# A change to a kernel

A Trainium2 kernel in raw Bass. Each change is traced through the code before it is run; then its result is given, and at the end why.

## The inputs

From the reference program:

~~~python
kernel_name = 'mk_gps_d1_gnn_r8_0a5db4'
~~~

The reference program's inputs, by name, type and shape:

~~~text
x: float32 [1250, 1024]
src: int32 [40000]
dst: int32 [40000]
L0_gnn_W_self0: float32 [1024, 1024]
L0_gnn_W_neigh0: float32 [1024, 1024]
L0_gnn_b0: float32 [1024]
L0_gnn_W_self1: float32 [1024, 1024]
L0_gnn_W_neigh1: float32 [1024, 1024]
L0_gnn_b1: float32 [1024]
L0_mix_Wq: float32 [1024, 1024]
L0_mix_Wk: float32 [1024, 1024]
L0_mix_Wv: float32 [1024, 1024]
L0_mix_proj: float32 [1024, 256]
L0_ffn_Wq: float32 [4, 1024, 1024]
L0_ffn_bq: float32 [4, 1024]
L0_ffn_Wk: float32 [4, 1024, 1024]
L0_ffn_bk: float32 [4, 1024]
L0_ffn_Wv: float32 [4, 1024, 1024]
L0_ffn_bv: float32 [4, 1024]
L0_ffn_Wg1: float32 [1024, 128]
L0_ffn_bg1: float32 [128]
L0_ffn_Wg2: float32 [128, 4]
L0_ffn_bg2: float32 [4]
L0_ffn_Wo: float32 [1024, 1024]
L0_ffn_bo: float32 [1024]
~~~

## The kernel

This version passes the check below. Parts that the changes do not touch are left out, as marked.

~~~python
import concourse.bass as bass
from concourse import mybir
from contextlib import ExitStack
class Count:
    def __init__(self):
        self.n, self.turn, self.per = 0, None, 0
    def add(self):
        self.n += 1
        return self.n if self.turn is None else self.turn * self.per + self.n
    def enter(self, turn, per):
        self.turn, self.per, self.start = turn, per, self.n
    def leave(self, turns):
        assert self.n - self.start == self.per, (self.n - self.start, self.per)
# ... lines 14 to 20 stand in the diff
    u32 = mybir.dt.uint32
    ALU, ACT, AX = mybir.AluOpType, mybir.ActivationFunctionType, mybir.AxisListType
    ds = bass.ds
    R, D = x.shape
    T = 125
    NT = R // T
    KB = D // 128
# ... lines 28 to 32 left out
    PF_ = proj.shape[1]
    PB = PF_ // 128
    DW = 32
    NW = -(-R // DW)
    AW = NW * DW
    KW = NT * DW
    NE = fWq.shape[0]
    H, HD = 16, 64
    WQ = 256
# ... lines 42 to 47 stand in the diff
    assert R == NT * T and E == ET * T and ET == NG * GE and NW % 2 == 0
    ctx = ExitStack()
    with ctx:
        def sb(name, shape, dt=f32):
            return ctx.enter_context(nc.sbuf_tensor(name, shape, dt))
        def sem(name):
            return ctx.enter_context(nc.semaphore(name))
        ident = sb("ident", [128, 128])
        ones = sb("ones", [128, 128])
        onesr = sb("onesr", [128, 2], f32r)
        b0c = sb("b0c", [128, KB])
        deginvB = sb("deginvB", [128, R])
        deginv = sb("deginv", [T, NT])
        degmax = sb("degmax", [1, 2])
        slow = sb("slow", [1, 1], i32)
        st6 = sb("st6", [T, 2, 6])
# ... lines 64 to 70 stand in the diff
        gidx = sb("gidx", [1, 8], u32)
        gidxf = sb("gidxf", [1, 8])
        hid = sb("hid", [128, 1])
# ... lines 74 to 81 stand in the diff
        arena = sb("arena", [128, ARENA // 4])
        def at(name, shape, dt, offset):
            return nc.alloc_sbuf_tensor_at(name, shape, dt, offset=base_at + offset)
        XTh = at("XTh", [128, KB, R], f32r, 0)
        XTl = at("XTl", [128, KB, R], f32r, 40000)
        o = 80000
        Wst = at("Wst", [128, 2, KB // 2, WQ], f32, o)
        o += 8192
        Wh = [at(f"Wh{i}", [128, KB, WQ], f32r, o + 8192 * i) for i in range(2)]
        Wl = [at(f"Wl{i}", [128, KB, WQ], f32r, o + 16384 + 8192 * i) for i in range(2)]
        o += 32768
        G0 = o
# ... lines 94 to 139 left out
        ot2 = [at(f"ot2{c}", [128, 4, CM], f32, G0 + 16384 + 6720 * c) for c in range(2)]
# ... lines 141 to 147 left out
        b2 = at("b2", [T, 2, D], f32, G0 + 10048)
        x2s = at("x2s", [T, 2, D], f32, G0 + 18240)
        x2n = at("x2n", [T, 2, D], f32, G0 + 26432)
        V0 = G0 + 40960
        y1h = at("y1h", [T, NT, D], f32r, V0)
        wg1 = at("wg1", [128, KB, 128], f32, G0 + 34816)
        wg2 = at("wg2", [128, NE], f32, G0 + 38912)
        bgr = at("bgr", [1, 8], f32, G0 + 38944)
# ... lines 156 to 169 stand in the diff
        ps = ctx.enter_context(nc.psum_tensor("ps", [128, 8 * 512], f32))
        def bank(i, p=128, n=512, c=0):
            return ps[0:p, 512 * i + c:512 * i + c + n]
# ... lines 173 to 179 stand in the diff
        for name, m in zip(names, tiles):
            N[name], HI[name], STORED[name] = n, h, st
            n += m
# ... lines 183 to 189 stand in the diff
        SIZE = dict(zip(names, tiles))
        def slot_free(ph, u, i):
            k = ORDER.index(ph)
            before = 0 if k == 0 else N[ORDER[k - 1]] + SIZE[ORDER[k - 1]] * (3 + u) // 4
            same = N[ph] + SIZE[ph] * (1 + u) // 4
            if isinstance(i, int):
# ... lines 196 to 213 left out
        s_acc = sem("s_acc")
        s_hi = sem("s_hi")
        s_done = sem("s_done")
        s_st = [sem(f"s_st{k}") for k in range(4)]
        s_dve = sem("s_dve")
# ... lines 219 to 237 left out
        s_T = sem("s_T")
        s_Thi = sem("s_Thi")
        s_Tlo = sem("s_Tlo")
# ... lines 241 to 262 left out
        s_b2 = [sem(f"s_b2{k}") for k in range(2)]
        s_x2 = [sem(f"s_x2{k}") for k in range(2)]
        s_x2n = sem("s_x2n")
        s_pool = sem("s_pool")
# ... lines 267 to 281 stand in the diff
        xt = x.rearrange("(t p) c -> t p c", p=T)
        def wait_apart(eng, sem_, value):
            eng.wait_ge(sem_, value)
            if not isinstance(value, int):
                eng.sem_inc(s_passed, 1)
        @block.sync
        def _(sp):
            for k in range(4):
                sp.sem_inc(s_st[k], 16)
# ... lines 291 to 299 left out
            sp.wait_ge(s_acc, N["KV"])
# ... lines 301 to 311 left out
            def store_cols(ph, outs, tb, per_quarter_blocks=2):
                with sp.Fori(0, 2) as i:
                    for j in range(12):
                        u, b, c = j // 6, j // 3 % 2, j % 3
                        c0, cn = CH[c]
                        slot = (N[ph] + j) % 4
                        sp.wait_ge(s_done, i * 12 + (4 + N[ph] + j + 1))
                        for o_, t_ in zip(outs, tb):
                            dst_ = o_[ds(i * 512 + (2 * u + b) * 128, 128), c0:c0 + cn]
                            sp.dma_start(dst_, t_[:, slot, 0:cn]).then_inc(s_st[slot], 16)
            def store_rows(ph, outs, tb):
                with sp.Fori(0, 2) as i:
                    for j in range(2 * NT):
                        u, t = j // NT, j % NT
                        slot = (N[ph] + j) % 4
                        sp.wait_ge(s_done, i * (2 * NT) + (4 + N[ph] + j + 1))
                        for o_, t_ in zip(outs, tb):
                            sp.dma_start(o_[t * T:(t + 1) * T, ds(i * 512 + u * WQ, WQ)], t_[0:T, slot, 0:WQ])\
                              .then_inc(s_st[slot], 16)
            def stored(ph_next):
                for k in range(4):
                    sp.wait_ge(s_st[k], STORED[ph_next])
# ... lines 334 to 368 left out
            for t in range(NT + 1):
                if t < NT:
                    if t >= 2:
                        sp.wait_ge(s_acc, N["X2"] + 2 * (t - 1))
                    sp.dma_start(adt[t % 2][:, :, :].bitcast(f32), adv[:, :, t * T:(t + 1) * T])\
                      .then_inc(s_at[t % 2], 16)
                    if t >= 2:
                        sp.wait_ge(s_done, 4 + N["X2"] + 2 * (t - 1))
                    sp.dma_start(b2[:, t % 2, :], base[t * T:(t + 1) * T, :]).then_inc(s_b2[t % 2], 16)
                if t >= 1:
                    sp.wait_ge(s_done, 4 + N["X2"] + 2 * t)
                    sp.dma_start(x2d[(t - 1) * T:t * T, :], x2s[:, (t - 1) % 2, :]).then_inc(s_x2[(t - 1) % 2], 16)
# ... lines 381 to 385 left out
                        sp.dma_start(bg1c[:, :], bg1.rearrange("(p a) -> p a", a=1)).then_inc(s_gw, 16)
            sp.wait_ge(s_acc, N["Q"])
            for k_, b_ in enumerate((fbq, fbk, fbv)):
# ... lines 389 to 409 stand in the diff
                sp.wait_ge(s_st[k], ST_END)
            sp.wait_ge(s_x2[0], 16 * (NT // 2))
            sp.wait_ge(s_x2[1], 16 * (NT // 2))
# ... lines 413 to 418 stand in the diff
            g.affine_select(out=ident[:, :], in_=ident[:, :], compare_op=ALU.not_equal, fill=1.0,
                            base=0, pattern=[[-1, 128]], channel_multiplier=1).then_inc(s_const, 1)
            imp = dict(allow_small_or_imprecise_dtypes=True)
            g.iota(iot[:, :], pattern=[[1, KW]], base=0, channel_multiplier=0, **imp).then_inc(s_const, 1)
            g.iota(tk[:, :], pattern=[[KW, NW]], base=0, channel_multiplier=0, **imp).then_inc(s_const, 1)
            g.iota(iotw[:, :], pattern=[[1, NW]], base=0, channel_multiplier=0, **imp).then_inc(s_const, 1)
            g.iota(iot4[:, :], pattern=[[1, NE]], base=0, channel_multiplier=0, **imp).then_inc(s_const, 1)
            g.iota(pcol[:, 0:1], pattern=[[0, 1]], base=NG, channel_multiplier=-1, **imp).then_inc(s_const, 1)
            g.iota(pcol[:, 1:2], pattern=[[0, 1]], base=1, channel_multiplier=1, **imp).then_inc(s_const, 1)
# ... lines 428 to 433 left out
            def cols_(i, u):
                c0 = i * 512 + u * WQ
# ... lines 436 to 480 left out
            g.wait_ge(s_gate, 1)
# ... lines 482 to 490 left out
            for q in range(12):
                for kh in range(2):
                    g.wait_ge(s_comb, 2 * q + kh + 1)
                    if kh == 0:
                        g.wait_ge(s_acc, slot_free("QKV"[q // 4], q % 2, q % 4 // 2))
                    gp[0] += 1
                    split_half(wst2[:, kh, 0, :, :], q % 2, kh, gp[0])
# ... lines 498 to 508 stand in the diff
                act.wait_ge(s_act, own.add())
            def highs(ph, loops, per, dst_of, bias_of=None, p=128, cols=None, slots=0, uses=0, after=None):
                with act.Fori(0, loops) as i:
                    for j in range(per):
                        slot = (N[ph] + j) % 4
                        n_ = cols(j)
                        wait_apart(act, s_acc, i * per + (N[ph] + j + 1))
                        if uses:
                            wait_apart(act, s_st[slot], i * (uses * per // 4) + (STORED[ph] + uses * (j // 4)))
                        b_ = bias_of(i, j) if bias_of else 0.0
                        act.activation(dst_of(i, j).bitcast(f32r) if uses else dst_of(i, j), bank(slot, p, n_),
                                       ACT.Identity if bias_of else ACT.Copy, bias=b_).then_inc(s_hi, 1)
                        if after:
                            after(i, j)
# ... lines 523 to 526 left out
            def transposed_hi(t, m):
                for b in range(2):
                    act.wait_ge(s_T, m(b))
                    act.copy(XTh[:, 4 * b:4 * b + 4, t], bank(4 + b, 128, 4 * T).rearrange("p (k n) -> p k n", n=T))\
                       .then_inc(s_Thi, 1)
# ... lines 532 to 568 left out
            for j in range(PB * 3):
                c0, cn = CH[j % 3]
# ... lines 571 to 593 left out
            with act.Fori(0, 2) as i:
                for j in range(12):
                    slot, cn = (N["S0"] + j) % 4, CH[j % 3][1]
                    wait_apart(act, s_acc, i * 12 + (N["S0"] + j + 1))
                    wait_apart(act, s_st[slot], i * 48 + (STORED["S0"] + 16 * (j // 4)))
                    act.copy(ot1[0][:, slot, 0:cn], bank(slot, 128, cn)).then_inc(s_done, 1)
                    window_out(act.snap(i * 12 + (2 * len(WIN_Y0) + j)), j % 2)
            for m in range(3 * KB):
                c0, cn = CH[m % 3]
                act.wait_ge(s_zt, m + 1)
                act.copy(XTh[:, m // 3, c0:c0 + cn], zt[:, m % 2, 0:cn]).then_inc(s_hh, 1)
            act.wait_ge(s_adj, 16)
            highs("Y1", 2, 2 * NT, lambda i, j: ot2[0][0:T, (N["Y1"] + j) % 4, 0:WQ], p=T, cols=lambda j: WQ, uses=32)
            with act.Fori(0, 2) as i:
                for j in range(2 * NT):
                    slot, u, t = (N["S1"] + j) % 4, j // NT, j % NT
                    act.wait_ge(s_done, i * (2 * NT) + (N["S1"] + j + 1))
                    act.dma_start(bs[:, slot, :], base[t * T:(t + 1) * T, ds(i * 512 + u * WQ, WQ)])\
                       .then_inc(s_bs[slot], 16)
            for t in range(NT):
                transposed_hi(slice(t * T, (t + 1) * T), lambda b: 2 * (NT + t) + b + 1)
            act.wait_ge(s_gmm, 1)
            act.wait_ge(s_gw, 16 * 4)
            act.activation(hid[:, :], bank(6, 128, 1), ACT.Relu, bias=bg1c[:, 0:1]).then_inc(s_ghid, 1)
            act.wait_ge(s_pool, 2)
            act.activation(gate[:, 33:34], gate[:, 32:33], ACT.Exp).then_inc(s_ghid, 1)
            for k in range(2):
# ... lines 621 to 642 stand in the diff
                    act.wait_ge(s_done, i * (2 * NT) + (N["O"] + j + 1))
                    act.dma_start(x2r[:, slot, :], x2d[t * T:(t + 1) * T, ds(i * 512 + u * WQ, WQ)])\
                       .then_inc(s_x2r[slot], 16)
        @block.vector
# ... lines 647 to 653 stand in the diff
                dve.wait_ge(s_dve, own.add())
            def flat(a):
                return a.rearrange("p a n -> p (a n)")
# ... lines 657 to 661 left out
            v_.tensor_copy(sf, raw[:, 0, :]).then_inc(s_dve, 1); own.add()
            v_.tensor_copy(df, raw[:, 1, :]).then_inc(s_dve, 1); own.add()
# ... lines 664 to 668 left out
            v_.scalar_tensor_tensor(slf, bf_, -float(T), sf, ALU.mult, ALU.add).then_inc(s_idx, 1)
            order(v_.scalar_tensor_tensor(kf, bf_, float(DW), df, ALU.mult, ALU.add))
            v_.scalar_tensor_tensor(kf, hf, float(KW - DW), kf, ALU.mult, ALU.add).then_inc(s_idx, 1)
# ... lines 672 to 715 left out
            def lows(ph, loops, per, hi_of, lo_of, bias_of=None, p=128, cols=None, before=None, own=None,
                     own_per=0):
                with dve.Fori(0, loops) as i:
                    if own:
                        own.enter(i, own_per)
                    for j in range(per):
                        if before:
                            before(i, j)
                        slot = (N[ph] + j) % 4
# ... lines 725 to 733 left out
            def normalise(src_, dst_, done, keep=None):
                for c in range(2):
                    v_.bn_stats(st6[:, c, :], src_[:, 512 * c:512 * c + 512]).then_inc(s_dve, 1)
                    last = own.add()
# ... lines 738 to 754 left out
            def transposed_lo(t, m, sums=None):
                for b in range(2):
                    dve.wait_ge(s_Thi, m(b))
                    a = bank(4 + b, 128, 4 * T).rearrange("p (k n) -> p k n", n=T)
                    if sums is not None:
                        v_.tensor_reduce(pooled[:, sums, 4 * b:4 * b + 4], a, AX.X, ALU.add).then_inc(s_dve, 1)
                        own.add()
                    v_.tensor_sub(XTl[:, 4 * b:4 * b + 4, t], a, XTh[:, 4 * b:4 * b + 4, t].bitcast(f32))\
                      .then_inc(s_Tlo, 1)
# ... lines 764 to 807 left out
            for j in range(PB * 3):
                c0, cn = CH[j % 3]
# ... lines 810 to 821 left out
                    v_.tensor_sub(kvl[:, b, j * WQ:(j + 1) * WQ], bank((N["KV"] + m) % 4, 128, WQ),
                                  kvh[:, b, j * WQ:(j + 1) * WQ].bitcast(f32)).then_inc(s_done, 1)
# ... lines 824 to 856 left out
            for m in range(3 * KB):
                c0, cn = CH[m % 3]
# ... lines 859 to 868 left out
            with dve.Fori(0, 2) as i:
                for j in range(2 * NT):
                    slot = (N["S1"] + j) % 4
# ... lines 872 to 892 left out
            dve.wait_ge(s_dve, own.n)
            order(v_.tensor_reduce(pool8[:, :], pooled[:, :, :].rearrange("p t k -> p k t"), AX.X, ALU.add))
            v_.tensor_scalar(pool8[:, :], pool8[:, :], 1.0 / R, None, ALU.mult).then_inc(s_pool, 1)
# ... lines 896 to 904 left out
            order(v_.tensor_scalar(gate[:, 34:35], gate[:, 33:34], 1.0, None, ALU.add))
            order(v_.reciprocal(gate[:, 40:41], gate[:, 34:35]))
            order(v_.tensor_mul(gate[:, 41:42], gate[:, 33:34], gate[:, 40:41]))
            for e in range(2):
                order(v_.tensor_scalar(gate[:, 44 + 4 * e:48 + 4 * e], iot4[:, :], gidxf[:, e:e + 1],
                                       gate[:, 40 + e:41 + e], ALU.is_equal, ALU.mult))
            v_.tensor_add(gate[:, 52:56], gate[:, 44:48], gate[:, 48:52]).then_inc(s_pool, 1)
            dve.wait_ge(s_gmm, 3)
# ... lines 913 to 921 stand in the diff
                order(v_.tensor_scalar(sa, sa, wsel[:, 0:1], None, ALU.mult))
                v_.scalar_tensor_tensor(sa, sb_, wsel[:, 1:2], sa, ALU.mult, ALU.add).then_inc(s_comb, 1)
            dve.wait_ge(s_gate, 1)
            for kh in range(2):
                combine(0, kh, 0)
            for a, ph in enumerate(("Q", "K")):
                def next_quarter(i, j):
                    if j % 6 in (1, 2):
# ... lines 930 to 984 stand in the diff
                for j in range(2 * NT):
                    slot, u, t = (N["O"] + j) % 4, j // NT, j % NT
                    dve.wait_ge(s_acc, i * (2 * NT) + (N["O"] + j + 1))
                    dve.wait_ge(s_x2r[slot], i * 80 + 16 * (j // 4 + 1))
                    dve.wait_ge(s_st[slot], i * 80 + (STORED["O"] + 16 * (j // 4)))
                    order(v_.tensor_add(ot[:, slot, :], bank(slot, T, WQ), x2r[:, slot, :]))
                    v_.tensor_add(ot[:, slot, :], ot[:, slot, :], boB[:, ds(i * 512 + u * WQ, WQ)]).then_inc(s_done, 1)
            own.leave(2)
# ... lines 993 to 998 stand in the diff
                mm(dst_, ah, bh, start=start, stop=False)
                mm(dst_, ah, bl, start=False, stop=False)
                return mm(dst_, al, bh, start=False, stop=stop)
            def wait_weights(i, ph, u):
                pe.wait_ge(s_wready, i * 4 + (2 * (WRDY[ph] + u + 1) + 2))
            def weights_stationary(ph, bh, bl, chunks, after=None):
                per = 4 * len(chunks)
                with pe.Fori(0, 2) as i:
                    for u in range(2):
                        wait_weights(i, ph, u)
                        for b in range(2):
                            for c, (c0, cn) in enumerate(chunks):
                                j = (2 * u + b) * len(chunks) + c
                                slot = (N[ph] + j) % 4
                                pe.wait_ge(s_done, i * per + (N[ph] + j + 1))
# ... lines 1014 to 1017 left out
                                ins.then_inc(s_acc, 1)
                                if after:
                                    after(i, j)
            def weights_moving(ph, ah, al, rows, count, after=None):
                per = 2 * count
                with pe.Fori(0, 2) as i:
                    for u in range(2):
                        wait_weights(i, ph, u)
                        for t in range(count):
                            j = u * count + t
                            slot = (N[ph] + j) % 4
# ... lines 1029 to 1066 left out
            def transposes(src_, sem_):
                for b in range(2):
                    for k in range(4):
                        c0 = (4 * b + k) * 128
                        ins = tr(bank(4 + b, 128, T, k * T), src_[:, c0:c0 + 128], ident[0:T, 0:T])
                    ins.then_inc(sem_, 1)
# ... lines 1073 to 1091 left out
            for t in range(1, NT + 2):
# ... lines 1093 to 1100 left out
                if t >= 2:
# ... lines 1102 to 1104 left out
                    for k in range(KB):
                        dst_ = bank(k // 2, 128, PF_, PF_ * (k % 2))
# ... lines 1107 to 1118 left out
            for j in range(PB * 3):
                n_ = N["QP"] + j
                c0, cn = CH[j % 3]
# ... lines 1122 to 1131 left out
            for j in range(4):
                pe.wait_ge(s_wv, 16 * (j + 1))
                for b in range(4):
                    if j:
                        pe.wait_ge(s_wtlo, 4 * (j - 1) + b + 1)
                    for k in range(2):
                        for e in range(2):
                            c0 = (2 * b + k) * 128
# ... lines 1140 to 1152 left out
            for t in range(NT):
                rows = slice(t * T, (t + 1) * T)
# ... lines 1155 to 1210 left out
            def aggregate_rows(fast):
                for t in range(NT + 1):
                    if t < NT:
                        pe.wait_ge(s_at[t % 2], 16 * (t // 2 + 1))
                        for c in range(2):
                            n_ = N["X2"] + 2 * t + c
                            cols = slice(512 * c, 512 * c + 512)
# ... lines 1218 to 1221 left out
                            ins.then_inc(s_acc, 1)
                    if t:
                        pe.wait_ge(s_x2n, t)
                        if t > 1:
                            pe.wait_ge(s_Tlo, 2 * (NT + t - 1))
# ... lines 1227 to 1233 left out
            for k in range(KB):
                ins = mm(bank(6, 128, 1), wg1[:, k, :], pool8[:, k:k + 1], start=k == 0, stop=k == KB - 1)
            ins.then_inc(s_gmm, 1)
            pe.wait_ge(s_ghid, 1)
            mm(bank(7, 1, NE), hid[:, :], wg2[:, :], start=True, stop=True).then_inc(s_gmm, 1)
            pe.wait_ge(s_pool, 3)
            mm(bank(6, NE, 128), gate[:, 52:56], ones[0:1, :], start=True, stop=True)
            mm(bank(7, 128, 2), ones[0:1, :], gate[:, 40:42], start=True, stop=True).then_inc(s_gmm, 1)
# ... lines 1242 to 1250 stand in the diff
            pe.wait_ge(s_gate, 2)
# ... lines 1252 to 1309 stand in the diff
        'L0_ffn_bk', 'L0_ffn_Wv', 'L0_ffn_bv', 'L0_ffn_Wg1', 'L0_ffn_bg1', 'L0_ffn_Wg2', 'L0_ffn_bg2', 'L0_ffn_Wo',
        'L0_ffn_bo']
# ... lines 1312 to 1318 stand in the diff
    import concourse.bacc as _bacc
    from concourse import mybir as _mybir
    from concourse.bass_utils import run_bass_kernel_spmd as _run
# ... lines 1322 to 1336 left out
~~~

## The check

Each version is built for the chip and then run in the instruction-level simulator with its race detector on. The run must end, and the outputs must be finite and agree with the reference within bounds. A version can fail by a data race, a semaphore race, a deadlock, NaN or inf, wrong values, a read of memory that it has not written, or a refusal by the build. The simulator fills memory that was never written with NaN and refuses most reads of bytes that still belong to an earlier tile. The race detector takes semaphore waits and drains, with what follows from them, as order. Queue order serves between TensorE's matmuls and transposes, except in the row-tile case below; on another engine it does not order a compute instruction's write after an earlier compute instruction's read, whatever the distance. It also counts as data races, when nothing orders them, two engines on one PSUM bank and 32-partition quadrant, reads included; two matmuls from different row tiles of one tiling mode into one bank and quadrant; and two Pool instructions in which different Q7 cores both read or both write the same 16 partitions, the cores being counted from each operand's start partition. A wait on an engine's compute instruction covers its earlier compute instructions. Most reads of SBUF or PSUM bytes last written under another tensor's name are refused, padding included.

## Change 1, to the kernel above

~~~diff
--- before.py
+++ after.py
@@ -14,7 +14,7 @@
         self.turn, self.n = None, self.start + self.per * turns
 def gps_layer_kernel(nc, x, src, dst, W_self0, W_neigh0, b0, W_self1, W_neigh1, b1,
                      mWq, mWk, mWv, proj, fWq, fbq, fWk, fbk, fWv, fbv, Wg1, bg1, Wg2, bg2,
-                     Wo, bo, out, adj, base, y0hi, y0lo, s0T, y1hi, y1lo, x2d, qhi, qlo, khi, klo,
+                     Wo, bo, out, adj, base, y0hi, y0lo, s0T, y1hi, y1lo, x2d, qhi, qlo, khi, klo, vhi, vlo,
                      degrow):
     f32, f32r = mybir.dt.float32, mybir.dt.float32r
     bf16, f16, i32 = mybir.dt.bfloat16, mybir.dt.float16, mybir.dt.int32
@@ -42,6 +42,10 @@
     NQ = D // WQ
     CH = [(0, 418), (418, 416), (834, 416)]
     CM = CH[0][1]
+    HB = 4
+    UN = 3 * NT
+    LAG = 3
+    MG = [(0, 4), (4, 8), (8, NT)]
     SCH = [(0, 512), (512, 512), (1024, R - 1024)]
     SCALE = 0.125
     FAST_MAX = 4096.0
@@ -64,7 +68,7 @@
         mv = sb("mv", [T, 8])
         stat = sb("stat", [T, NT, 2])
         zcol = sb("zcol", [T, 2])
-        qkb = sb("qkb", [128, 2 * KB])
+        qkvb = sb("qkvb", [128, 3 * KB])
         pooled = sb("pooled", [128, NT, KB])
         pool8 = sb("pool8", [128, KB])
         gate = sb("gate", [1, 64])
@@ -74,8 +78,7 @@
         wsel = sb("wsel", [128, 2])
         w4 = sb("w4", [NE, 128])
         iot4 = sb("iot4", [1, NE])
-        att_m = sb("att_m", [T, 2, 4])
-        att_r = sb("att_r", [T, 2, 2])
+        att_m = sb("att_m", [T, 2])
         ARENA = 203136
         base_at = nc.sbuf_base
         base_at += -base_at % 32
@@ -156,14 +159,19 @@
         bg1c = at("bg1c", [128, 1], f32, G0 + 38976)
         wst2 = at("wst2", [128, 2, 2, KB // 2, WQ], f32, G0)
         b3 = at("b3", [NE, 3, D], f32, V0)
-        bvB = at("bvB", [T, D], f32, G0 + 30720)
-        v = at("v", [T, NT, D], f32, V0)
-        QS = [at(f"QS{i}", [128, R], f32r, 5024 * i) for i in range(2)]
-        KH = [at(f"KH{i}", [128, R], f32r, 10048 + 5024 * i) for i in range(2)]
-        KL = [at(f"KL{i}", [128, R], f32r, 20096 + 5024 * i) for i in range(2)]
-        Pt = [at(f"Pt{i}", [T, R], f32, 30144 + 5024 * i) for i in range(2)]
-        PT = [at(f"PT{i}", [T, NT, T], f32, 40192 + 5024 * i) for i in range(2)]
-        ao = at("ao", [T, NT, D], f32, G0)
+        QK0 = [80000, 80000 + 20096, G0, G0 + 20096]
+        KH = [at(f"KH{i}", [128, R], f32r, QK0[i]) for i in range(HB)]
+        QS = [at(f"QS{i}", [128, R], f32r, QK0[i] + 5024) for i in range(HB)]
+        KM = [at(f"KM{i}", [HD + 2, R], f32r, QK0[i] + 10048) for i in range(HB)]
+        QM = [at(f"QM{i}", [HD + 2, R], f32r, QK0[i] + 15072) for i in range(HB)]
+        VS = [at(f"VS{i}", [T, NT, 2 * HD], f32r, V0 + 5120 * i) for i in range(2)]
+        VL = [at(f"VL{i}", [T, NT, HD], f32r, V0 + 10240 + 2560 * i) for i in range(2)]
+        EX = [at(f"EX{i}", [T, CM], f32, V0 + 15360 + 1696 * i) for i in range(3)]
+        EH = [at(f"EH{i}", [T, CM], f32r, V0 + 20448 + 1696 * i) for i in range(4)]
+        EL = [at(f"EL{i}", [T, CM], f32r, V0 + 27232 + 1696 * i) for i in range(4)]
+        RB = at("RB", [HD, CM], f32, V0 + 34016)
+        OB = [at(f"OB{i}", [128, CM], f32, V0 + 35712 + 1696 * i) for i in range(2)]
+        MB = at("MB", [T, 2, HD + 2], f32r, V0 + 39104)
         x2r = at("x2r", [T, 4, WQ], f32, V0)
         ot = at("ot", [T, 4, WQ], f32, V0 + 4096)
         boB = at("boB", [T, D], f32, V0 + 8192)
@@ -173,7 +181,7 @@
         names = ["Mq", "Mk", "GT", "QP", "KV", "NUM", "Y0", "S0", "HT", "Y1", "S1", "X2", "Q", "K", "V", "O"]
         tiles = [KB, KB, 4, PB * 3, 4 * PB, 2 * NT, 4 * NT, 3 * KB, 3 * KB, 4 * NT, 4 * NT, 2 * NT, 3 * KB, 3 * KB,
                  4 * NT, 4 * NT]
-        split = {"Mq", "Mk", "GT", "KV", "Y0", "Y1", "Q", "K"}
+        split = {"Mq", "Mk", "GT", "KV", "Y0", "Y1", "Q", "K", "V"}
         N, HI, STORED = {}, {}, {}
         n = h = 0
         st = 16
@@ -183,7 +191,7 @@
             h += m if name in split else 0
             if name in ("S0", "S1", "O"):
                 st += 16 * (m // 4)
-            if name in ("Y0", "Y1", "Q", "K"):
+            if name in ("Y0", "Y1", "Q", "K", "V"):
                 st += 32 * (m // 4)
         END, ST_END = n, st
         ORDER = ["Mq", "Mk", "KV", "Y0", "S0", "Y1", "S1", "Q", "K", "V", "O"]
@@ -267,15 +275,22 @@
         s_gmm = sem("s_gmm")
         s_ghid = sem("s_ghid")
         s_gate = sem("s_gate")
-        s_qk = [sem(f"s_qk{k}") for k in range(2)]
+        s_qk = [sem(f"s_qk{k}") for k in range(HB)]
+        s_v = [sem(f"s_v{k}") for k in range(2)]
+        s_fill = sem("s_fill")
         s_s = sem("s_s")
         s_mx = sem("s_mx")
-        s_exp = sem("s_exp")
-        s_pt = sem("s_pt")
-        s_ta = sem("s_ta")
-        s_tb = sem("s_tb")
+        s_mb = sem("s_mb")
+        s_mt = sem("s_mt")
+        s_mr = sem("s_mr")
+        s_sc = sem("s_sc")
+        s_eh = sem("s_eh")
+        s_ex = sem("s_ex")
+        s_el = [sem("s_el0"), sem("s_el1"), sem("s_el2")]
         s_pv = sem("s_pv")
-        s_ev = sem("s_ev")
+        s_ob = sem("s_ob")
+        s_ao = sem("s_ao")
+        s_aol = sem("s_aol")
         s_x2r = [sem(f"s_x2r{k}") for k in range(4)]
         s_bo = sem("s_bo")
         block = ctx.enter_context(nc.Block())
@@ -389,21 +404,32 @@
                 sp.dma_start(b3[:, k_, :], b_).then_inc(s_eb, 16)
             store_cols("Q", [qhi, qlo], ot2)
             store_cols("K", [khi, klo], ot2)
+            store_rows("V", [vhi, vlo], ot2)
             stored("V")
-            def head_stacks(hh, slot):
-                for d_, a_, b_ in ((QS, qhi, qlo), (KH, khi, khi), (KL, klo, klo)):
-                    sp.dma_start(d_[slot][0:HD, :].bitcast(f32), a_[ds(hh, HD), :] if not isinstance(hh, int)
-                                 else a_[hh:hh + HD, :]).then_inc(s_qk[slot], 16)
-                    sp.dma_start(d_[slot][HD:128, :].bitcast(f32), b_[ds(hh, HD), :] if not isinstance(hh, int)
-                                 else b_[hh:hh + HD, :]).then_inc(s_qk[slot], 16)
+            def load_qk(h):
+                k, rows = h % HB, slice(h * HD, (h + 1) * HD)
+                for d_, a_ in ((KH[k][0:HD], khi), (KH[k][HD:128], khi), (QS[k][0:HD], qhi), (QS[k][HD:128], qlo),
+                               (KM[k][0:HD], klo), (QM[k][0:HD], qhi)):
+                    sp.dma_start(d_.bitcast(f32), a_[rows, :]).then_inc(s_qk[k], 16)
+            def load_v(h):
+                k, cols = h % 2, slice(h * HD, (h + 1) * HD)
+                for d_, a_ in ((VS[k][:, :, 0:HD], vhi), (VL[k][:, :, :], vlo)):
+                    sp.dma_start(d_.bitcast(f32), a_.rearrange("(s p) c -> p s c", p=T)[:, :, cols])\
+                      .then_inc(s_v[k], 16)
             sp.wait_ge(s_acc, N["O"])
-            head_stacks(0, 0)
-            head_stacks(HD, 1)
-            with sp.Fori(0, H // 2 - 1) as i:
-                for u in range(2):
-                    sp.wait_ge(s_s, i * (2 * NT) + NT * (u + 1))
-                    head_stacks(sp.snap(i * 128 + (2 + u) * HD), u)
-            sp.wait_ge(s_pv, H * NT)
+            load_qk(0)
+            load_qk(1)
+            stored("O")
+            load_v(0)
+            load_v(1)
+            load_qk(2)
+            load_qk(3)
+            for h in range(1, H - 1):
+                sp.wait_ge(s_pv, 4 + UN * h)
+                load_v(h + 1)
+                if h + 3 < H:
+                    load_qk(h + 3)
+            sp.wait_ge(s_pv, 4 + H * UN)
             sp.dma_start(boB[:, :], bo.partition_broadcast(T)).then_inc(s_bo, 16)
             store_rows("O", [out], [ot])
             for k in range(4):
@@ -413,6 +439,7 @@
         @block.gpsimd
         def _(g):
             g.sem_inc(s_wready, 2)
+            g.sem_inc(s_el[1], 2)
             g.memset(ident[:, :], 0.0).then_inc(s_gp, 1)
             g.memset(ones[:, :], 1.0).then_inc(s_const, 1)
             g.wait_ge(s_gp, 1)
@@ -498,11 +525,35 @@
                     if q < 11:
                         g.wait_ge(s_wready, 2 * WRDY["Q"] + 2 + 2 * q + kh + 1)
                         expert_load(q + 1, kh)
+            g.wait_ge(s_acc, N["O"])
+            for k in range(4):
+                g.wait_ge(s_st[k], STORED["O"])
+            for k in range(HB):
+                g.memset(KM[k][HD:HD + 2, :].bitcast(f32), 1.0).then_inc(s_fill, 1)
+                g.wait_ge(s_fill, k + 1)
+            for k in range(2):
+                g.memset(VS[k][:, :, HD:2 * HD].bitcast(f32), 1.0).then_inc(s_fill, 1)
+                g.wait_ge(s_fill, HB + k + 1)
+            g.memset(MB[:, :, 0:HD].bitcast(f32), 0.0).then_inc(s_fill, 1)
+            def odd_lows(i, hh):
+                for q in range(UN):
+                    n = hh * UN + q
+                    if q % 2:
+                        cn = CH[q // NT][1]
+                        wait_apart(g, s_ex, i * (HB * UN) + (n + 1 + 2))
+                        g.tensor_sub(EL[n % 4][:, 0:cn], EX[n % 3][:, 0:cn], EH[n % 4][:, 0:cn].bitcast(f32))\
+                         .then_inc(s_el[1], 1)
+            with g.Fori(0, H // HB - 1) as i:
+                for hh in range(HB):
+                    odd_lows(i, hh)
+            for hh in range(HB - 1):
+                odd_lows(H // HB - 1, hh)
+            g.wait_ge(s_pv, 4 + UN * (H - 2))
             quarters("O", Wo, 24)
         @block.scalar
         def _(act):
             act.sem_inc(s_winev, 2)
-            act.sem_inc(s_ta, 1)
+            act.sem_inc(s_ex, 2)
             own = Count()
             def order(ins):
                 ins.then_inc(s_act, 1)
@@ -621,22 +672,45 @@
                 act.wait_ge(s_x2[k], 16 * (NT // 2))
             for a, ph in enumerate(("Q", "K")):
                 highs(ph, 2, 12, lambda i, j: ot2[0][:, (N[ph] + j) % 4, 0:CH[j % 3][1]],
-                      bias_of=lambda i, j: qkb[:, ds(i * 4 + (KB * a + j // 3), 1)], cols=lambda j: CH[j % 3][1], uses=32)
-            def exps(m, i, first):
-                n = lambda k, c: i * (2 * NT * k) + (m * k + c) if not first else m * k + c
-                s = m % 2
-                act.wait_ge(s_mx, n(1, 1))
-                act.activation(Pt[s][:, :], ps[0:T, 1536 * s:1536 * s + R], ACT.Exp, bias=att_m[:, s, 2:3],
-                               scale=SCALE, accum_out=att_r[:, s, 0:1]).then_inc(s_exp, 1)
-                for c, b0_, nb in ((0, 0, 4), (2, 8, 2)):
-                    act.wait_ge(s_pt, n(3, c + 1))
-                    act.copy(PT[s][:, b0_:b0_ + nb, :], bank(6 + (3 * m + c) % 2, T, nb * T)
-                             .rearrange("p (b n) -> p b n", n=T)).then_inc(s_ta, 1)
-            with act.Fori(0, H // 2) as i:
-                for m in range(2 * NT):
-                    exps(m, i, False)
-            for t in range(NT):
-                transposed_hi(slice(t * T, (t + 1) * T), lambda b: 2 * (2 * NT + t) + b + 1)
+                      bias_of=lambda i, j: qkvb[:, ds(i * 4 + (KB * a + j // 3), 1)], cols=lambda j: CH[j % 3][1], uses=32)
+            highs("V", 2, 2 * NT, lambda i, j: ot2[0][0:T, (N["V"] + j) % 4, 0:WQ], p=T, cols=lambda j: WQ, uses=32)
+            def maxima_rows(i, h1, grp):
+                t0, t1 = MG[grp]
+                act.wait_ge(s_mt, i * (HB * NT) + (h1 * NT + t1))
+                act.copy(QM[h1 % HB][HD:HD + 2, t0 * T:t1 * T], ps[HD:HD + 2, 3584:3584 + (t1 - t0) * T])\
+                   .then_inc(s_mr, 1)
+            def output_hi(i, k):
+                h, (c0, cn) = k // 3, CH[k % 3]
+                rows = slice(HD * (h % 2), HD * (h % 2) + HD)
+                blk = i * (HB // 2) + h // 2
+                act.wait_ge(s_ob, i * (3 * HB) + (k + 1 + 2))
+                act.activation(XTh[rows, ds(blk, 1), c0:c0 + cn].rearrange("p a n -> p (a n)"), OB[k % 2][rows, 0:cn],
+                               ACT.Identity, bias=qkvb[rows, ds(blk + 2 * KB, 1)]).then_inc(s_ao, 1)
+            def heads(i, last):
+                for n in range(HB * UN):
+                    h, q = n // UN, n % UN
+                    c, j = q // NT, q % NT
+                    cn = CH[c][1]
+                    for grp in range(3):
+                        if q == 3 * (MG[grp][1] - 1) + 2 and not (last and h == HB - 1):
+                            maxima_rows(i, h + 1, grp)
+                    src_ = bank(3 + n % 2, T, cn)
+                    wait_apart(act, s_sc, i * (HB * UN) + (n + 1))
+                    act.wait_ge(s_pv, i * (HB * UN) + (n + 1))
+                    act.activation(EH[n % 4][:, 0:cn], src_, ACT.Exp, scale=SCALE).then_inc(s_eh, 1)
+                    if last and h == HB - 1 and q >= 3 and (n - 3) % 2:
+                        act.wait_ge(s_el[2], (q - 3) // 2 + 1)
+                    else:
+                        act.wait_ge(s_el[(n - 3) % 2], i * (HB * UN // 2) + ((n - 3) // 2 + 1 + 2))
+                    act.activation(EX[n % 3][:, 0:cn], src_, ACT.Exp, scale=SCALE).then_inc(s_ex, 1)
+                    if n >= 16 and n % NT == 6:
+                        output_hi(i, n // NT - 1)
+                output_hi(i, 3 * HB - 1)
+            for grp in range(3):
+                maxima_rows(0, 0, grp)
+            with act.Fori(0, H // HB - 1) as i:
+                heads(i, False)
+            heads(H // HB - 1, True)
             with act.Fori(0, 2) as i:
                 for j in range(2 * NT):
                     slot, u, t = (N["O"] + j) % 4, j // NT, j % NT
@@ -647,7 +721,8 @@
         def _(dve):
             v_ = nc.vector
             dve.sem_inc(s_done, 4)
-            dve.sem_inc(s_tb, 1)
+            dve.sem_inc(s_el[0], 2)
+            dve.sem_inc(s_ob, 2)
             own = Count()
             def order(ins):
                 ins.then_inc(s_dve, 1)
@@ -913,9 +988,7 @@
             order(v_.tensor_copy(w4[:, :], bank(6, NE, 128)))
             v_.tensor_copy(wsel[:, :], bank(7, 128, 2)).then_inc(s_gate, 1)
             dve.wait_ge(s_gmm, 4)
-            for c in range(2):
-                order(v_.tensor_copy(bvB[:, 512 * c:512 * c + 512], bank(4 + c, T, 512)))
-            v_.tensor_copy(qkb[:, :], bank(6, 128, 2 * KB)).then_inc(s_gate, 1)
+            v_.tensor_copy(qkvb[:, :], bank(6, 128, 3 * KB)).then_inc(s_gate, 1)
             def combine(q4, kh, q):
                 sa, sb_ = wst2[:, kh, 0, :, :], wst2[:, kh, 1, :, :]
                 dve.wait_ge(s_we[kh], q4 * 32 + 32 * (q + 1))
@@ -930,55 +1003,68 @@
                         combine(i * 2, j % 6 - 1, 4 * a + j // 6 + 1)
                 lows(ph, 2, 12, lambda i, j: ot2[0][:, (N[ph] + j) % 4, 0:CH[j % 3][1]],
                      lambda i, j: ot2[1][:, (N[ph] + j) % 4, 0:CH[j % 3][1]].bitcast(f32r),
-                     bias_of=lambda i, j: qkb[:, ds(i * 4 + (KB * a + j // 3), 1)], cols=lambda j: CH[j % 3][1],
+                     bias_of=lambda i, j: qkvb[:, ds(i * 4 + (KB * a + j // 3), 1)], cols=lambda j: CH[j % 3][1],
                      before=next_quarter, own=own, own_per=4)
             for q in range(4):
                 for t in range(NT):
                     if t in (1, 2) and q < 3:
                         combine(0, t - 1, 8 + q + 1)
                     j = q * NT + t
-                    dve.wait_ge(s_acc, N["V"] + j + 1)
-                    v_.tensor_add(v[:, t, q * WQ:(q + 1) * WQ], bank((N["V"] + j) % 4, T, WQ),
-                                  bvB[:, q * WQ:(q + 1) * WQ]).then_inc(s_done, 1)
-            def top(m, val):
-                s = m % 2
-                dve.wait_ge(s_s, val(1, 1))
-                v_.tensor_reduce(att_m[:, s, 0:1], ps[0:T, 1536 * s:1536 * s + 1024], AX.X, ALU.max).then_inc(s_dve, 1)
-                return own.add()
-            def rest(m):
-                s = m % 2
-                order(v_.tensor_reduce(att_m[:, s, 1:2], ps[0:T, 1536 * s + 1024:1536 * s + R], AX.X, ALU.max))
-                v_.tensor_scalar(att_m[:, s, 2:3], att_m[:, s, 0:1], att_m[:, s, 1:2], -SCALE, ALU.max, ALU.mult)\
+                    slot = (N["V"] + j) % 4
+                    dve.wait_ge(s_hi, HI["V"] + j + 1)
+                    v_.tensor_sub(ot2[1][0:T, slot, 0:WQ].bitcast(f32r), bank(slot, T, WQ), ot2[0][0:T, slot, 0:WQ])\
+                      .then_inc(s_done, 1)
+            def maxima(i, m, first_bank=0):
+                n = i * (HB * NT) + m
+                dve.wait_ge(s_s, n + 1)
+                v_.tensor_reduce(att_m[:, 0:1], ps[0:T, 512 * first_bank:512 * first_bank + R], AX.X, ALU.max)\
                   .then_inc(s_mx, 1)
-            def step(m, i, ahead):
-                s = m % 2
-                def val(k, c, m_=m):
-                    return m_ * k + c + 7 * 2 * NT * k if i is None else i * (2 * NT * k) + (m_ * k + c)
-                dve.wait_ge(s_pt, val(3, 2))
-                v_.tensor_copy(PT[s][:, 4:8, :], bank(6 + (3 * m + 1) % 2, T, 4 * T).rearrange("p (b n) -> p b n", n=T))\
-                  .then_inc(s_tb, 1)
-                if ahead:
-                    top(m, lambda k, c: val(k, c, m + 2))
-                dve.wait_ge(s_pv, val(1, 1))
-                order(v_.reciprocal(att_r[:, s, 1:2], att_r[:, s, 0:1]))
-                hcol = (14 + m // NT) * HD if i is None else None
-                dst_ = ao[:, m % NT, hcol:hcol + HD] if i is None else ao[:, m % NT, ds(i * 128 + (m // NT) * HD, HD)]
-                v_.tensor_scalar(dst_, ps[0:T, 1536 * s + 1280:1536 * s + 1280 + HD], att_r[:, s, 1:2], None, ALU.mult)\
-                  .then_inc(s_ev, 1)
-                if ahead:
-                    rest(m)
-            for m in range(2):
-                top(m, lambda k, c: m + 1)
-                rest(m)
-            with dve.Fori(0, H // 2 - 1) as i:
-                own.enter(i, 3 * 2 * NT)
-                for m in range(2 * NT):
-                    step(m, i, True)
-            own.leave(H // 2 - 1)
-            for m in range(2 * NT):
-                step(m, None, m + 2 < 2 * NT)
+                dve.wait_ge(s_mx, n + 1)
+                if m >= 2:
+                    dve.wait_ge(s_mt, n - 1)
+                order(v_.tensor_scalar(MB[:, m % 2, HD:HD + 1], att_m[:, 0:1], -1.0, None, ALU.mult))
+                v_.scalar_tensor_tensor(MB[:, m % 2, HD + 1:HD + 2], att_m[:, 0:1], -1.0,
+                                        MB[:, m % 2, HD:HD + 1].bitcast(f32), ALU.mult, ALU.subtract).then_inc(s_mb, 1)
+            def output(i, k):
+                h, cn = k // 3, CH[k % 3][1]
+                rows = slice(HD * (h % 2), HD * (h % 2) + HD)
+                dve.wait_ge(s_pv, i * (HB * UN) + (NT * (k + 1) + 4))
+                order(v_.reciprocal(RB[:, 0:cn], ps[HD:128, 2560 + 512 * (k % 2):2560 + 512 * (k % 2) + cn]))
+                v_.tensor_mul(OB[k % 2][rows, 0:cn], bank(5 + k % 2, HD, cn), RB[:, 0:cn]).then_inc(s_ob, 1)
+            def output_lo(i, k):
+                h, (c0, cn) = k // 3, CH[k % 3]
+                rows = slice(HD * (h % 2), HD * (h % 2) + HD)
+                blk = i * (HB // 2) + h // 2
+                dve.wait_ge(s_ao, i * (3 * HB) + (k + 1))
+                v_.scalar_tensor_tensor(XTl[rows, ds(blk, 1), c0:c0 + cn].rearrange("p a n -> p (a n)"),
+                                        OB[k % 2][rows, 0:cn], qkvb[rows, ds(blk + 2 * KB, 1)],
+                                        XTh[rows, ds(blk, 1), c0:c0 + cn].rearrange("p a n -> p (a n)").bitcast(f32),
+                                        ALU.add, ALU.subtract).then_inc(s_aol, 1)
+            def heads(i, last):
+                for n in range(HB * UN):
+                    h, q = n // UN, n % UN
+                    cn = CH[q // NT][1]
+                    last_head = last and h == HB - 1
+                    if q % 3 == 0 and not last_head:
+                        maxima(i, (h + 1) * NT + q // 3)
+                    if n % 2 == 0 or last_head:
+                        dve.wait_ge(s_ex, i * (HB * UN) + (n + 1 + 2))
+                        v_.tensor_sub(EL[n % 4][:, 0:cn], EX[n % 3][:, 0:cn], EH[n % 4][:, 0:cn].bitcast(f32))\
+                          .then_inc(s_el[2 * (n % 2)], 1)
+                    if n % NT == 9 + LAG - NT and n >= NT:
+                        output(i, n // NT - 1)
+                    if n % NT == 6 and n >= 16:
+                        output_lo(i, n // NT - 1)
+                output(i, 3 * HB - 1)
+                output_lo(i, 3 * HB - 1)
+            dve.wait_ge(s_fill, HB + 3)
             for t in range(NT):
-                transposed_lo(slice(t * T, (t + 1) * T), lambda b: 2 * (2 * NT + t) + b + 1)
+                maxima(0, t, 3 * (t % 2))
+            with dve.Fori(0, H // HB - 1) as i:
+                own.enter(i, HB * (NT + 3))
+                heads(i, False)
+            own.leave(H // HB - 1)
+            heads(H // HB - 1, True)
             dve.wait_ge(s_bo, 16)
             with dve.Fori(0, 2) as i:
                 own.enter(i, 2 * NT)
@@ -993,6 +1079,7 @@
         @block.tensor
         def _(pe):
             mm, tr = nc.tensor.matmul, nc.tensor.transpose
+            pe.sem_inc(s_pv, 4)
             pe.sem_inc(s_ohfree, RING // GE)
             pe.wait_ge(s_const, 10)
             def three(dst_, ah, al, bh, bl, start, stop):
@@ -1242,9 +1329,7 @@
             pe.wait_ge(s_gate, 1)
             pe.wait_ge(s_eb, 16 * 3)
             pe.wait_ge(s_Tlo, 4 * NT)
-            for c in range(2):
-                mm(bank(4 + c, T, 512), w4[:, 0:T], b3[:, 2, 512 * c:512 * c + 512], start=True, stop=True)
-            for a in range(2):
+            for a in range(3):
                 for k in range(KB):
                     ins = mm(bank(6, 128, 1, a * KB + k), b3[:, a, k * 128:(k + 1) * 128], w4[:, 0:1], start=True, stop=True)
             ins.then_inc(s_gmm, 1)
@@ -1252,58 +1337,77 @@
             weights_stationary("Q", XTh, XTl, CH)
             weights_stationary("K", XTh, XTl, CH)
             weights_moving("V", XTh, XTl, T, NT)
-            def scores(m, u):
-                s, t = m % 2, m % NT
+            def query_scores(i, m, first_bank=0):
+                n, t, k = i * (HB * NT) + m, m % NT, m // NT % HB
+                if m:
+                    if first_bank == 0 or m >= 2:
+                        pe.wait_ge(s_mx, n if m >= NT else m - 1)
+                if t == 0:
+                    pe.wait_ge(s_qk[k], i * 96 + 96 * (m // NT // HB + 1))
                 for c0, cn in SCH:
-                    dst_ = ps[0:T, 1536 * s + c0:1536 * s + c0 + cn]
-                    q_ = QS[u][:, t * T:(t + 1) * T]
-                    mm(dst_, q_, KH[u][:, c0:c0 + cn], start=True, stop=False)
-                    ins = mm(dst_, q_, KL[u][:, c0:c0 + cn], start=False, stop=True)
+                    dst_ = ps[0:T, 512 * first_bank + c0:512 * first_bank + c0 + cn]
+                    mm(dst_, QS[k][:, t * T:(t + 1) * T], KH[k][:, c0:c0 + cn], start=True, stop=False)
+                    ins = mm(dst_, QS[k][0:HD, t * T:(t + 1) * T], KM[k][0:HD, c0:c0 + cn], start=False, stop=True)
                 ins.then_inc(s_s, 1)
-            def step(m, i):
-                s = m % 2
-                def val(k, c):
-                    return m * k + c + 7 * 2 * NT * k if i is None else i * (2 * NT * k) + (m * k + c)
-                for c, b0_, nb in ((0, 0, 4), (1, 4, 4), (2, 8, 2)):
-                    if c == 0:
-                        pe.wait_ge(s_exp, val(1, 1))
-                        pe.wait_ge(s_tb, val(1, 1))
-                    else:
-                        pe.wait_ge(s_ta, val(2, c))
-                    for b in range(nb):
-                        ins = tr(bank(6 + (3 * m + c) % 2, T, T, b * T), Pt[s][:, (b0_ + b) * T:(b0_ + b + 1) * T],
-                                 ident[0:T, 0:T])
-                    ins.then_inc(s_pt, 1)
-                if i is not None or m + 2 < 2 * NT:
-                    if m + 2 == NT:
-                        pe.wait_ge(s_qk[1], i * 96 + 96 if i is not None else 96 * (H // 2))
-                    if m + 2 == 2 * NT:
-                        pe.wait_ge(s_qk[0], i * 96 + 192)
-                    scores(m + 2, (m + 2) // NT % 2)
-                pe.wait_ge(s_ta, val(2, 3))
-                pe.wait_ge(s_tb, val(1, 2))
-                hc = (14 + m // NT) * HD
-                for b in range(NT):
-                    v_in = v[:, b, hc:hc + HD] if i is None else v[:, b, ds(i * 128 + (m // NT) * HD, HD)]
-                    ins = mm(ps[0:T, 1536 * s + 1280:1536 * s + 1280 + HD], PT[s][:, b, :], v_in,
-                             start=b == 0, stop=b == NT - 1)
-                ins.then_inc(s_pv, 1)
+            def maxima_row(i, m):
+                t = m % NT
+                grp = [t in range(a, b) for a, b in MG].index(True)
+                pe.wait_ge(s_mb, i * (HB * NT) + (m + 1))
+                if t == MG[grp][0] and m:
+                    pe.wait_ge(s_mr, i * (3 * HB) + (m // NT * 3 + grp))
+                tr(bank(7, HD + 2, T, (t - MG[grp][0]) * T), MB[:, m % 2, :].bitcast(f32), ident[0:T, 0:T])\
+                    .then_inc(s_mt, 1)
+            def key_scores(i, n):
+                k, q = n // UN, n % UN
+                (c0, cn), j = CH[q // NT], q % NT
+                keys = slice(j * T, (j + 1) * T)
+                if q == 0:
+                    pe.wait_ge(s_mr, i * (3 * HB) + 3 * (k + 1))
+                pe.wait_ge(s_ex, i * (HB * UN) + (n + 1))
+                mm(bank(3 + n % 2, T, cn), KH[k][:, keys], QS[k][:, c0:c0 + cn], start=True, stop=False)
+                mm(bank(3 + n % 2, T, cn), KM[k][:, keys], QM[k][:, c0:c0 + cn], start=False, stop=True)\
+                    .then_inc(s_sc, 1)
+            def values(i, n, last):
+                h, q = n // UN, n % UN
+                cn, j = CH[q // NT][1], q % NT
+                chunk = 3 * h + q // NT
+                out_ = 5 + chunk % 2
+                if q == 0:
+                    pe.wait_ge(s_v[h % 2], i * (16 * HB) + 32 * (h // 2 + 1))
+                if j == 0:
+                    pe.wait_ge(s_ob, i * (3 * HB) + (chunk + 1))
+                pe.wait_ge(s_eh, i * (HB * UN) + (n + 1))
+                mm(bank(out_, 128, cn), VS[h % 2][:, j, :], EH[n % 4][:, 0:cn], start=j == 0, stop=False)
+                mm(bank(out_, HD, cn), VL[h % 2][:, j, :], EH[n % 4][:, 0:cn], start=False, stop=False)
+                if last and h == HB - 1 and n % 2:
+                    pe.wait_ge(s_el[2], q // 2 + 1)
+                else:
+                    pe.wait_ge(s_el[n % 2], i * (HB * UN // 2) + (n // 2 + 1 + 2))
+                mm(bank(out_, 128, cn), VS[h % 2][:, j, :], EL[n % 4][:, 0:cn], start=False, stop=j == NT - 1)\
+                    .then_inc(s_pv, 1)
+            def heads(i, last):
+                for n in range(HB * UN + LAG):
+                    h, q = n // UN, n % UN
+                    ahead = not (last and h == HB - 1) and n < HB * UN
+                    if q % 3 == 0 and ahead:
+                        query_scores(i, (h + 1) * NT + q // 3)
+                    if n < HB * UN:
+                        key_scores(i, n)
+                    if n >= LAG:
+                        values(i, n - LAG, last)
+                    if q % 3 == 1 and ahead:
+                        maxima_row(i, (h + 1) * NT + q // 3)
             pe.wait_ge(s_done, 4 + N["O"])
-            pe.wait_ge(s_qk[0], 96)
-            scores(0, 0)
-            scores(1, 0)
-            with pe.Fori(0, H // 2 - 1) as i:
-                for m in range(2 * NT):
-                    step(m, i)
-            for m in range(2 * NT):
-                step(m, None)
+            pe.wait_ge(s_fill, HB + 3)
             for t in range(NT):
-                if t == 0:
-                    pe.wait_ge(s_ev, H * NT)
-                else:
-                    pe.wait_ge(s_Tlo, 2 * (2 * NT + t))
-                transposes(ao[:, t, :], s_T)
-            pe.wait_ge(s_Tlo, 6 * NT)
+                query_scores(0, t, 3 * (t % 2))
+                if t:
+                    maxima_row(0, t - 1)
+            maxima_row(0, NT - 1)
+            with pe.Fori(0, H // HB - 1) as i:
+                heads(i, False)
+            heads(H // HB - 1, True)
+            pe.wait_ge(s_aol, 3 * H)
             weights_moving("O", XTh, XTl, T, NT)
 _INS = ['x', 'src', 'dst', 'L0_gnn_W_self0', 'L0_gnn_W_neigh0', 'L0_gnn_b0', 'L0_gnn_W_self1', 'L0_gnn_W_neigh1',
         'L0_gnn_b1', 'L0_mix_Wq', 'L0_mix_Wk', 'L0_mix_Wv', 'L0_mix_proj', 'L0_ffn_Wq', 'L0_ffn_bq', 'L0_ffn_Wk',
@@ -1312,7 +1416,7 @@
 _OUTS = [((1250, 1024), 'float32')]
 _SCRATCH = [("adj", (1250, 1280)), ("base", (1250, 1024)), ("y0hi", (1250, 1024)), ("y0lo", (1250, 1024)),
             ("s0T", (1024, 1250)), ("y1hi", (1250, 1024)), ("y1lo", (1250, 1024)), ("x2d", (1250, 1024)),
-            ("qhi", (1024, 1250)), ("qlo", (1024, 1250)), ("khi", (1024, 1250)), ("klo", (1024, 1250)),
+            ("qhi", (1024, 1250)), ("qlo", (1024, 1250)), ("khi", (1024, 1250)), ("klo", (1024, 1250)), ("vhi", (1250, 1024)), ("vlo", (1250, 1024)),
             ("degrow", (1250,))]
 def kernel(**inputs):
     import numpy as _np
~~~

### Trace

1. Hunks in order.
- Signature and scratch: vhi, vlo added.
- Constants HB=4, UN=30, LAG=3, MG.
- qkvb [128,24] replaces qkb; att_m becomes [T,2]; att_r goes.
- Arena: KH/QS/KM/QM ×4, VS, VL, EX×3, EH×4, EL×4, RB, OB×2, MB; v, bvB, KL, Pt, PT, ao go.
- V joins split and the stored phases.
- Semaphores: s_qk×4, s_v, s_fill, s_mb, s_mt, s_mr, s_sc, s_eh, s_ex, s_el×3, s_ob, s_ao, s_aol.
- SP: V stored, per-head loads. Pool: fills, odd lows, then Wo quarters. ACT: exps, maxima rows, output highs. DVE: maxima, even lows, outputs. PE: scores, values; final wait on s_aol.

2. Space. QK0 blocks are 4·5024 = 20096 bytes; a row of R=1250 fp32 is 5000. The first two blocks end at 80000+40192 = 120192. G0 = 80000+8192+32768 = 120960, so they fit. Blocks 2 and 3 end at G0+40192 < V0 = G0+40960. V region: VS 2·5120 (10·128·4), VL 2·2560 ends 15360, EX 3·1696 ends 20448, EH ends 27232, EL ends 34016, RB 35712, OB 39104, MB 2·66·4 = 528 ends 39632. V0+39632 = 120960+40960+39632 = 201552 < 203136. CM·4 = 1672 fits 1696.

3. Banks. query_scores uses banks 0-2, key_scores 3-4, values 5-6, maxima row bank 7. In the prologue first_bank alternates 0 and 3. Chunks of 418 columns fit 512. MG groups hold at most 4·125 = 500 columns. Each engine's access needs a wait against PE's writes to the same bank.

4. Prologue. query_scores t=0 (bank 0), t=1 (bank 3) without s_mx, t=2 waits s_mx ≥ 1, which is m−1; the reduce of DVE maxima 0 then done. t=9 waits 8. Then head 1, m=10: waits s_mx ≥ n = 10. Bank 0 was last read by m=8 and bank 3 by m=9: covered. key_scores n=0 writes bank 3, after s_mx 10 on the same engine. Good. But m=0 of a later loop trip: n = i·40+m with m from 10 to 49; "m >= NT" gives n. Good.

5. Loop maxima: heads(i) uses m = (h+1)·10 + q/3, 10..49, n = 40i+m. The s_s, s_mx, s_mb, s_mt values are cumulative: the prologue counts 10, trip 0 counts 10..49. Trip 0 ends at 50, trip 1 begins 40+10 = 50. Good. Last trip, i=3, hh 0..2: m to 39, total 160.

6. MB double buffer: m≥2 waits s_mt ≥ n−1, the transpose of n−2 done. att_m[:,0:1] is rewritten by the reduce of n+1 while STT of n may be reading it. Does a wait cover that? Within maxima, reduce then wait s_mx, tensor_scalar with order (waited), then the STT incrementing s_mb, not waited by DVE. Next maxima: its reduce waits s_s ≥ n+2. PE order for m+1: query_scores(m+1) precedes or follows maxima_row(m)? In heads, query_scores at q%3=0, maxima_row(m) at q%3=1, which waits s_mb ≥ m+1, then query_scores(m+1). So s_s n+2 implies s_mb through PE. In the prologue, query_scores(t) precedes maxima_row(t−1). So s_s ≥ t+1 comes before PE's wait s_mb ≥ t.

7. So, prologue: for the reduce of t=1, DVE waits s_s ≥ 2. PE's query_scores(1) has no wait on s_mb. The reduce of t=1 writes att_m[:,0:1], which the STT of t=0 reads. Does anything order it? The DVE sequence: tensor_scalar (ordered), STT(0) → s_mb, wait s_s ≥ 2, reduce(1). STT completion is not waited on. For t=2: query_scores(2) waits s_mx ≥ 1, preceding STT(1). maxima_row(0) sits on PE after query_scores(1), before query_scores(2), giving STT(0) only. So STT(1) against reduce(2) is unordered too. For m≥2 the s_mt wait comes after the reduce. A write after an earlier read on the same engine is not ordered by the DVE queue under the check's rule.

8. Is there another path? The `order` helper's lines partly omitted: `ins.then_inc(s_dve, 1)`, then a wait on own.add(). It orders its own instruction, tensor_scalar, and DVE's earlier compute instructions before STT, not the STT itself. STT increments only s_mb; DVE never waits s_mb. A wait on s_s or s_mx: s_mx(1) comes after the reduce(1) itself. The race therefore stands: STT(0) reads att_m[:,0:1] as in0, with reduce(1) writing the same bytes. The skill's Vector page says that the next op is held until the pipe drains in some cases, yet warns that this is not a data-visibility fence. The check states plainly that queue order does not order a write after an earlier read on such engines.

9. Does the steady loop have the same? Step 6 says no: PE's maxima_row carries s_mb. From the prologue's end: maxima_row(9) precedes query_scores(10), so that is closed.

10. Other reuse. RB: reciprocal(k+1) against tensor_mul(k) reading RB: waits s_pv ≥ NT(k+2)+4; values chunk k+2 waits s_ob ≥ k+2, but chunk k+1 waits s_ob ≥ k+1, i.e. with the initial 2, output k−2. Does s_pv of chunk k+1 imply s_ob for k? Not directly; between them DVE runs output_lo(k), waiting s_ao ≥ k+1, and ACT's output_hi waits s_ob ≥ k+3. Order: output(k) at n = 10(k+1)+2, output_lo(k) at n%10 = 6, then output(k+1). Closed by s_ao.

11. EX[n%3] rewritten at n+3: ACT waits s_el of n−3 before EX(n). EH[n%4] rewritten at n: waits s_pv ≥ n+1 with initial 4, i.e. values n−4 done, including its EL use. EL[n%4] is written after s_ex(n), behind the same wait. QM rows: partitions 64-65 from PSUM 64-65, start legal. KM rows 64:66 memset by Pool, loads write 0:64.

12. Matmul rows: a K=64 matmul after K=128 in one accumulation, then K=66; single row position 0. M=64 VL matmul accumulates on partitions 0-63 after start over 128. Column/row tiles: the K=64 matmul `QS[k][0:HD]` may occupy a row tile at 0 while the K=128 one uses all; these are not different row tiles of one mode. TensorE order serves.

13. OB: rows of 64 partitions written from banks 5/6 at partitions 0-63 to rows 64-127, with RB at 0-63; output partition shift is a quadrant change only. tensor_mul takes one PSUM input and one SBUF. XTl op: inputs OB, XTh, qkvb at the same rows.

14. Loads. SP load_qk(h+3) waits s_pv ≥ 4+30h: values of head h−1 done; slot (h+3)%4 = (h−1)%4. Query scores of head h−1 are earlier still on PE. load_v(h+1) likewise. Waits in PE: s_qk i·96 + 96·(m//10//4+1); m=40 gives slot 0, 96·2. Good.

15. Ranking. The unordered pair in the DVE prologue is certain by structure, since no wait joins STT(t) to reduce(t+1); it is met at the second maximum. The forecast is a data race on att_m.

Verdict before the run: it fails with a data race (chance of passing: 23 in 100).

### Result

The version failed with a data race.

~~~text
RaceCondition: Single-core race (core 0)
WRITE(att_m) without proper synchronization with prior op READ(att_m) which is DVE instruction #1643, but this WRITE is only synchronized with DVE instructions through #1642.
Prior Instruction I-11402 : DVE TensorScalarPtr wait:S[s_dve]>=547 out=[dt.float32r@MB_159_set+65:[[132, 125], [1, 1]]] in=[dt.float32@att_m_set:[[2, 125], [1, 1]], -1, dt.float32@MB_159_set+64:[[132, 125], [1, 1]]] op0=AluOpType.mult reverse0=False op1=AluOpType.subtract reverse1=False apply_transpose=False is_tensor_scalar_addr=False is_scalar_tensor_tensor=True is_tensor_tensor_scan=False negate_second_output=False  update:S[s_mb]++1
Current Instruction I-11404 : DVE TensorReduce wait:S[s_s]>=2 out=[dt.float32@att_m_set:[[2, 125], [1, 1]]] in=[dt.float32@ps_set+1536:[[4096, 125], [1, 1250]]] op=AluOpType.max axis=AxisListType.X  update:S[s_mx]++1
~~~

## Trying a fix

Steps 7 and 8 found it: the message's I-11402 is `maxima(0, 0)`'s `scalar_tensor_tensor` (#1643), and I-11404, behind `s_s>=2`, is the reduce of t=1. A DVE wait on `s_mb` in the prologue supplies the order; step 9 shows the loop needs none.

~~~diff
--- before.py
+++ after.py
@@ -1060,4 +1060,6 @@
             dve.wait_ge(s_fill, HB + 3)
             for t in range(NT):
+                if t:
+                    dve.wait_ge(s_mb, t)
                 maxima(0, t, 3 * (t % 2))
             with dve.Fori(0, H // HB - 1) as i:
~~~

Before the reduce of t, `s_mb` at t means the `scalar_tensor_tensor` of t-1 has finished reading `att_m`. The awaited increment comes from an earlier instruction of the same engine, so no deadlock is added, and `own` keeps its count. The main risk is a second fault that this early stop hid, in the head loops or in the final projection; the recounted waits on `RB`, `OB`, `EX`, `EH` and `EL` hold. Chance of passing: 77 in 100.

The patched version passed the check.

The run confirms that the wait on `s_mb` closes the reported pair and that nothing else stops the check; it was not run on a chip. The patch cures the fault. Its cost is that each prologue reduce after the first now waits for the preceding `scalar_tensor_tensor` to finish. Issuing `maxima_row(0, t - 1)` before `query_scores(0, t, 3 * (t % 2))` would also carry `s_mb` (not run), but the scores of t would then be issued only after the `scalar_tensor_tensor` of t - 1 has finished.

## Why change 1 failed

The rule comes from the check's statement: queue order on the vector engine does not order a write after an earlier read. Before the change, the `tensor_scalar` that read the maxima raised `s_mx`, and the tensor engine issued the scores of m + 2 only behind `s_exp`, so `s_s` carried that read's completion.

On a chip harm is unlikely (not run): the Trainium skill describes the engine's queue as strict FIFO, and the reduce consumes 1250 elements before its result while the read is one element per partition. Its measured same-engine hazard is read after write.

The trace in hindsight. The cause was reached correctly. Step 7 decided it, and step 8 excluded the other waits.

Step 10 is false in three numbers. "values chunk k+2 waits s_ob ≥ k+2" should be k+3, "chunk k+1 waits s_ob ≥ k+1" should be k+2, and "output k−2" should be output k−1, since the wait is `chunk + 1` with 2 added beforehand. Its close through `s_ao` still holds.

Step 8 is wrong that the lines of `order` are partly omitted: the diff prints `ins.then_inc(s_dve, 1)` and the kernel text prints `dve.wait_ge(s_dve, own.add())`. Its reading that they leave the `scalar_tensor_tensor` uncovered is right. Step 12's row-tile reading gave no line.

To carry over. When a loop's prologue runs the producer one item further ahead than its steady state, recheck every single-buffered scratch column: follow the next writer's wait back to the last reader's completion, whether through another engine or by a wait of the same engine, since for this check vector-queue order does not order a write after an earlier read.
